# A change to a kernel

A Trainium2 kernel in Tile for eight cores. Each change is traced through the code before it is run; then its result is given, and at the end why.

## The inputs

From the reference program:

~~~python
kernel_name = 'mk_recurrent_d2_jaxref_r8_a46f0c'
~~~

The reference program's inputs, by name, type and shape, before any split over the cores:

~~~text
L0_attn_hidden_states: bfloat16 [8, 512, 256]
L0_attn_Wq: bfloat16 [256, 2048]
L0_attn_Wk: bfloat16 [256, 1024]
L0_attn_Wv: bfloat16 [256, 1024]
L0_attn_Wg: bfloat16 [256, 8]
L0_attn_Wc: bfloat16 [2048, 256]
L0_attn_bc: bfloat16 [256]
L0_ffn_Wr: bfloat16 [32, 256]
L0_ffn_br: bfloat16 [32]
L0_ffn_W1: bfloat16 [32, 128, 256]
L0_ffn_W2: bfloat16 [32, 256, 128]
L0_ffn_Ws1: bfloat16 [256, 256]
L0_ffn_Ws2: bfloat16 [256, 256]
L1_attn_Wu: bfloat16 [256, 256]
L1_attn_bu: bfloat16 [256]
L1_attn_Wv: bfloat16 [256, 256]
L1_attn_bv: bfloat16 [256]
L1_attn_Wg1: bfloat16 [64, 256]
L1_attn_bg1: bfloat16 [64]
L1_attn_Wg2: bfloat16 [256, 64]
L1_attn_bg2: bfloat16 [256]
L1_attn_conv_w: bfloat16 [256, 1, 3]
L1_attn_conv_b: bfloat16 [256]
L1_ffn_w_router: bfloat16 [256, 16]
L1_ffn_we1: bfloat16 [16, 256, 128]
L1_ffn_we3: bfloat16 [16, 256, 128]
L1_ffn_we2: bfloat16 [16, 128, 256]
L1_ffn_ws1: bfloat16 [256, 512]
L1_ffn_ws3: bfloat16 [256, 512]
L1_ffn_ws2: bfloat16 [512, 256]
~~~

## The kernel

This version passes the check below.

~~~python
import contextlib
from concourse import mybir
import concourse.bass as bass
from concourse.masks import make_identity
BF = mybir.dt.bfloat16
F32 = mybir.dt.float32
AF = mybir.ActivationFunctionType
ALU = mybir.AluOpType
AX = mybir.AxisListType
PSUM = bass.MemoryType.PSUM
DRAM = bass.MemoryType.DRAM
def input_shard_spec():
    return {"L0_attn_hidden_states": (("core_a", "core_b", "hbm"), None, None)}
def kernel(tc, ins, outs):
    nc = tc.nc
    V, S, G, T = nc.vector, nc.scalar, nc.gpsimd, nc.tensor
    out = outs[0]
    def evac(eng, dst, src):
        if eng == "V":
            V.tensor_copy(dst, src)
        else:
            S.activation(dst, src, AF.Copy)
    pools = contextlib.ExitStack()
    with (
        tc.tile_pool(name="w", bufs=1) as w,
        tc.tile_pool(name="wk", bufs=2) as wk,
        tc.tile_pool(name="dr", bufs=1, space=DRAM) as dr,
        tc.tile_pool(name="psC", bufs=2, space=PSUM) as psC,
        tc.tile_pool(name="psD", bufs=1, space=PSUM) as psD,
        pools,
    ):
        pj = contextlib.ExitStack()
        psP = pj.enter_context(tc.tile_pool(name="psP", bufs=4, space=PSUM))
        def A(name="A"):
            return psA.tile([128, 1024], F32, tag="A", name=name)
        def C(name="C"):
            return psC.tile([128, 512], F32, tag="C", name=name)
        def D(i, name="D", bf=False):
            return psD.tile([128, 1024] if bf else [128, 512], BF if bf else F32, tag="D%d" % i, name=name)
        def Cb(name="Cb"):
            return psC.tile([128, 1024], BF, tag="C", name=name)
        def W(shape, dt, name, tag=None):
            return w.tile(shape, dt, name=name, tag=tag or name)
        def load(name, shape, ap, tag=None):
            t = W(shape, BF, name, tag)
            nc.sync.dma_start(out=t[:], in_=ap)
            return t
        def load_T(name, src, rows, cols):
            t = W([128, cols // 128, rows], BF, name)
            nc.sync.dma_start_transpose(out=t[:], in_=src[:, :])
            return t
        x_in = ins["L0_attn_hidden_states"]
        xb = load("xb", [128, 4, 256], x_in.rearrange("o (a p) c -> p (o a) c", p=128))
        wg = load("wg", [128, 2, 8], ins["L0_attn_Wg"].rearrange("(k p) n -> p k n", p=128))
        wrT = load_T("wrT", ins["L0_ffn_Wr"], 32, 256)
        br = W([128, 32], BF, "br")
        nc.vector.memset(br[:], 0.0)
        nc.sync.dma_start(out=br[0:1, :], in_=ins["L0_ffn_br"].rearrange("(o n) -> o n", o=1))
        wkv = W([128, 2, 2, 1024], BF, "wkv", "t_kv")
        wkk, wv = wkv[:, 0], wkv[:, 1]
        nc.sync.dma_start(out=wkk, in_=ins["L0_attn_Wk"].rearrange("(k p) n -> p k n", p=128))
        wq = load("wq", [128, 2, 2048], ins["L0_attn_Wq"].rearrange("(k p) n -> p k n", p=128), "t_q")
        nc.sync.dma_start(out=wv, in_=ins["L0_attn_Wv"].rearrange("(k p) n -> p k n", p=128))
        Ld = {}
        Ld["wuT"] = load_T("wuT", ins["L1_attn_Wu"], 256, 256)
        Ld["wvT"] = load_T("wvT", ins["L1_attn_Wv"], 256, 256)
        Ld["wg1T"] = W([128, 2, 128], BF, "wg1T")
        nc.vector.memset(Ld["wg1T"][:, :, 64:128], 0.0)
        nc.sync.dma_start_transpose(out=Ld["wg1T"][:, :, 0:64], in_=ins["L1_attn_Wg1"][:, :])
        wg2 = load("wg2", [128, 2, 64], ins["L1_attn_Wg2"].rearrange("(k p) n -> p k n", p=128))
        cwt = load("cwt", [128, 2, 3], ins["L1_attn_conv_w"].rearrange("(k p) o n -> p k (o n)", p=128))
        b4 = W([128, 5, 2], BF, "b4")
        with nc.allow_non_contiguous_dma(reason="small bias loads"):
            for i, n in enumerate(("L1_attn_bu", "L1_attn_bv", "L1_attn_bg2")):
                nc.sync.dma_start(out=b4[:, i, :], in_=ins[n].rearrange("(k p) -> p k", p=128))
            nc.sync.dma_start(out=b4[:, 4, :], in_=ins["L1_attn_conv_b"].rearrange("(k p) -> p k", p=128))
            nc.sync.dma_start(out=b4[0:64, 3, 0:1], in_=ins["L1_attn_bg1"].rearrange("(p o) -> p o", o=1))
        Ld["wr1"] = load("wr1", [128, 2, 16], ins["L1_ffn_w_router"].rearrange("(k p) n -> p k n", p=128))
        w1T = W([128, 2, 32, 128], BF, "w1T")
        nc.sync.dma_start_transpose(out=w1T[:].rearrange("p k e m -> p k (e m)"),
                                    in_=ins["L0_ffn_W1"].rearrange("e m d -> (e m) d"))
        w2T = W([128, 32, 256], BF, "w2T")
        nc.sync.dma_start_transpose(out=w2T[:].rearrange("p e d -> p (e d)").unsqueeze(1),
                                    in_=ins["L0_ffn_W2"].rearrange("e d m -> (e d) m"))
        ident = W([128, 128], BF, "ident")
        make_identity(nc, ident[:])
        ones1 = W([128, 128], BF, "ones1")
        V.memset(ones1[:], 1.0)
        mhalf = W([128, 4], F32, "mhalf")
        V.memset(mhalf[:], -0.5)
        v = W([128, 4, 8, 129], BF, "v", "t_v")
        V.memset(v[:, :, :, 128:129], 1.0)
        offt = W([8, 1], F32, "offt")
        OFF = 6.906768
        V.memset(offt[:], OFF)
        identf = W([8, 8], F32, "identf")
        make_identity(nc, identf[:])
        lg3 = W([128, 512], BF, "lg3")
        G.memset(lg3[:], 0.0)
        sel = W([128, 8, 128], BF, "sel", "go")
        G.memset(sel[:], 0.0)
        for q in range(2):
            G.affine_select(sel[:], sel[:], pattern=[[-1, 8], [0, 128]], compare_op=ALU.not_equal, fill=1.0,
                            base=-32 * q, channel_multiplier=1)
        zr = W([128, 256], F32, "zr")
        V.memset(zr[:], 0.0)
        warm = W([128, 512], BF, "warm", "t_GA")
        V.memset(warm[:], 0.0)
        class LN:
            def __init__(self, src, a0, dst, nm):
                self.src, self.a0, self.dst = src, a0, dst
                self.st = W([128, 2, 6], F32, nm + "st")
                self.mv = W([128, 2, 2], F32, nm + "mv")
                self.rs = W([128, 2], F32, nm + "rs")
            def stats(self, i):
                V.bn_stats(self.st[:, i, :], self.src[:, self.a0 + i, :])
            def aggr(self):
                for i in range(2):
                    V.bn_aggr(self.mv[:, i, :], self.st[:, i, :])
                V.tensor_scalar(self.rs[:], self.mv[:, :, 1], 1e-5, None, op0=ALU.add)
            def rstd(self):
                G.tensor_tensor(self.rs[:], self.rs[:], mhalf[:, 0:2], op=ALU.pow)
            def norm(self):
                for i in range(2):
                    V.tensor_scalar(self.dst[:, self.a0 + i, :], self.src[:, self.a0 + i, :],
                                    self.mv[:, i, 0:1], self.rs[:, i:i + 1], op0=ALU.subtract, op1=ALU.mult)
        def tr_half(src, a0, p):
            for k in range(2):
                for i in range(2):
                    T.transpose(p[:, k * 256 + i * 128:k * 256 + (i + 1) * 128],
                                src[:, a0 + i, k * 128:(k + 1) * 128], ident[:])
        def tr_evac(eng, dst, off, p):
            evac(eng, dst[:, :, off:off + 256], p[:, 0:512].rearrange("p (k t) -> p k t", k=2))
        def flat(t):
            return t.rearrange("p a b -> p (a b)")
        manual = contextlib.ExitStack()
        manual.enter_context(tc.manual_schedule(engines={
            mybir.EngineType.PE, mybir.EngineType.Activation, mybir.EngineType.DVE, mybir.EngineType.Pool}))
        wp = D(0, "warmp")
        for i in range(13):
            T.matmul(wp[:], warm[:, 0:128], warm[:], start=True, stop=True)
        xn = W([128, 4, 256], BF, "xn", "t_xn")
        xT = W([128, 2, 512], BF, "xT0")
        lns = [LN(xb, 2 * hf, xn, "n0%d" % hf) for hf in range(2)]
        for f in ("stats0", "stats1", "aggr", "rstd", "norm"):
            for ln in lns:
                if f[:-1] == "stats":
                    ln.stats(int(f[-1]))
                else:
                    getattr(ln, f)()
        for hf in range(2):
            p = Cb("xTp")
            tr_half(xn, 2 * hf, p)
            tr_evac("VA"[hf], xT, hf * 256, p)
        ga = W([8, 512], F32, "ga", "sa1")[:]
        gm = W([8, 512], F32, "gm", "x1")[:]
        lg = W([8, 512], F32, "lg")
        ng = W([128, 4, 8], F32, "ng")
        GA = W([128, 8, 384], BF, "GA", "t_GA")
        blkA = ((0, 0, 256, 0), (1, 128, 256, 256))
        blkB = ((0, 256, 512, 0), (1, 256, 512, 256), (2, 256, 512, 512), (3, 384, 512, 768))
        gp = C("gp")
        for k in range(2):
            T.matmul(gp[0:8, :], wg[:, k, :], xT[:, k, :], start=k == 0, stop=k == 1)
        S.activation(ga, gp[0:8, :], AF.Abs, bias=offt[:])
        V.tensor_scalar(gm, gp[0:8, :], OFF, 0.0, op0=ALU.add, op1=ALU.min)
        S.activation(ga, ga, AF.Exp, scale=-1.0)
        S.activation(ga, ga, AF.Ln, bias=1.0)
        def fg_scan():
            V.tensor_tensor_scan(lg[:], gm, ga, 0.0, op0=ALU.add, op1=ALU.subtract)
            V.tensor_copy(lg3[0:8, :], lg[:])
            V.tensor_tensor(lg3[32:40, :], lg[:], lg3[0:8, :], op=ALU.subtract)
        ngp = [None]
        def fg_tr():
            ngp[0] = C("ngp")
            for j in range(4):
                T.transpose(ngp[0][:, j * 8:(j + 1) * 8], lg[:, j * 128:(j + 1) * 128], identf[:])
        def fg_ng():
            V.tensor_scalar(ng[:].rearrange("p a b -> p (a b)"), ngp[0][:, 0:32], -1.0, None, op0=ALU.mult)
        def gates(hf, h, ring):
            Gt, blk = (GA, blkA) if hf == 0 else (Ld["GB"], blkB)
            p = D(ring, "lgp")
            T.matmul(p[:, 0:256], sel[:, h, :], lg3[:, hf * 256:(hf + 1) * 256], start=True, stop=True)
            for (j, t0, t1, o) in blk:
                S.activation(Gt[:, h, o:o + t1 - t0], p[:, t0 - hf * 256:t1 - hf * 256], AF.Exp,
                             bias=ng[:, j, h:h + 1])
                if t0 <= j * 128:
                    m = (j + 1) * 128 - t0
                    d = Gt[:, h, o:o + m]
                    G.affine_select(d, d, pattern=[[1, m]], compare_op=ALU.is_ge, fill=0.0,
                                    base=t0 - j * 128, channel_multiplier=-1)
        xnl = W([128, 4, 256], BF, "xnl", "t_xl")
        xn32 = W([128, 4, 256], F32, "xn32", "t_GB")
        xTl = W([128, 2, 512], BF, "xTl", "t_xTl")
        nb = W([128, 4], F32, "nb")
        def rt_lo(hf):
            mv, rs = lns[hf].mv, lns[hf].rs
            n = nb[:, 2 * hf:2 * hf + 2]
            V.scalar_tensor_tensor(n, mv[:, :, 0], -1.0, rs[:], op0=ALU.mult, op1=ALU.mult)
            for i in range(2):
                a = 2 * hf + i
                G.tensor_scalar(xn32[:, a, :], xb[:, a, :], rs[:, i:i + 1], nb[:, a:a + 1],
                                op0=ALU.mult, op1=ALU.add)
                G.tensor_tensor(xnl[:, a, :], xn32[:, a, :], xn[:, a, :], op=ALU.subtract)
        def rt_tr(hf):
            p = Cb("xTlp")
            tr_half(xnl, 2 * hf, p)
            tr_evac("A", xTl, hf * 256, p)
        sg = W([128, 4, 8, 4], F32, "sg")
        sgf = sg[:].rearrange("p a g e -> p (a g e)")
        def rt_mm():
            rp = C("rp")
            for a in range(4):
                o = rp[:, a * 32:(a + 1) * 32]
                for k in range(2):
                    T.matmul(o, xT[:, k, a * 128:(a + 1) * 128], wrT[:, k, :], start=k == 0, stop=False)
                    T.matmul(o, xTl[:, k, a * 128:(a + 1) * 128], wrT[:, k, :], start=False, stop=False)
                T.matmul(o, ones1[:], br[:], start=False, stop=True)
            S.activation(sgf, rp[:, 0:128], AF.Exp, scale=-1.0)
        t4 = W([128, 32, 6], F32, "t4")
        gw = W([128, 4, 8], F32, "gw")
        m8 = W([128, 4, 8], F32, "m8")
        gk = W([128, 4, 8], F32, "gk")
        ms = W([128, 4, 32], F32, "ms")
        m8b = W([128, 4, 8], F32, "m8b")
        ek = W([128, 4, 32], F32, "ek")
        rsum = W([128, 4], F32, "rsum")
        gate = W([128, 4, 32], BF, "gate")
        gT = W([32, 512], BF, "gT")
        gTd = dr.tile([32, 512], BF, name="gTd")
        def rt_1():
            V.tensor_scalar(sgf, sgf, 1.0, None, op0=ALU.add)
            V.reciprocal(sgf, sgf)
        sg3 = sg[:].rearrange("p a g e -> p (a g) e")
        def rt_2():
            V.tensor_tensor(t4[:, :, 0:3], sg3[:, :, 0:3], sg3[:, :, 1:4], op=ALU.add)
            V.tensor_tensor(t4[:, :, 3:5], sg3[:, :, 0:2], sg3[:, :, 2:4], op=ALU.add)
            V.tensor_tensor(t4[:, :, 5:6], sg3[:, :, 0:1], sg3[:, :, 3:4], op=ALU.add)
            V.reduce_max(gw[:].rearrange("p a g -> p (a g)"), t4[:], axis=AX.X)
        def rt_3():
            for a in range(4):
                V.max(m8[:, a, :], gw[:, a, :])
            V.tensor_tensor(gk[:], gw[:], m8[:, :, 3:4].to_broadcast([128, 4, 8]), op=ALU.is_ge)
            V.tensor_tensor(ms[:].rearrange("p a (g e) -> p (a g) e", e=4), sg3,
                            gk[:].rearrange("p a g -> p (a g)").unsqueeze(2).to_broadcast([128, 32, 4]), op=ALU.mult)
        def rt_4():
            for a in range(4):
                V.max(m8b[:, a, :], ms[:, a, :])
            V.tensor_tensor(ek[:], ms[:], m8b[:, :, 5:6].to_broadcast([128, 4, 32]), op=ALU.is_ge)
            V.tensor_tensor(ms[:], ms[:], ek[:], op=ALU.mult)
        def rt_5():
            V.reduce_sum(rsum[:], ms[:], axis=AX.X)
            V.tensor_scalar(rsum[:], rsum[:], 1e-20, None, op0=ALU.add)
            V.reciprocal(rsum[:], rsum[:])
            V.scalar_tensor_tensor(gate[:], ms[:], 2.5, rsum[:].unsqueeze(2).to_broadcast([128, 4, 32]),
                                   op0=ALU.mult, op1=ALU.mult)
        def load_gates(src, e, hf, parts=1):
            t = wk.tile([128, 16, 256], BF, name="gb")
            d = 16 // parts
            for i in range(0, 16, d):
                nc.sync.dma_start(
                    out=t[:, i:i + d, :],
                    in_=src[e + i:e + i + d, hf * 256:(hf + 1) * 256].unsqueeze(0).to_broadcast([128, d, 256]))
            return t
        gbs = {}
        def rt_6():
            gtp = Cb("gtp")
            for a in range(4):
                T.transpose(gtp[0:32, a * 128:(a + 1) * 128], gate[:, a, :], ident[:])
            V.tensor_copy(gT[:], gtp[0:32, 0:512])
            nc.sync.dma_start(out=gTd[:], in_=gT[:])
            gbs[0, 0] = load_gates(gTd, 0, 0, 4)
            gbs[0, 1] = load_gates(gTd, 16, 0)
        bias = W([128, 5, 2], F32, "bias")
        hb = W([128, 2], F32, "hb")
        cwf = W([128, 2, 3], F32, "cwf")
        wg2T = W([128, 2, 128], BF, "wg2T")
        def l1_const():
            V.tensor_copy(bias[:, 0:3, :], b4[:, 0:3, :])
            V.tensor_copy(bias[:, 4, :], b4[:, 4, :])
            V.tensor_copy(bias[0:64, 3, 0:1], b4[0:64, 3, 0:1])
            V.tensor_scalar(hb[:], bias[:, 2, :], 0.5, None, op0=ALU.mult)
            V.tensor_copy(cwf[:], cwt[:])
            wtp = Cb("wtp")
            for k in range(2):
                T.transpose(wtp[0:64, k * 128:(k + 1) * 128], wg2[:, k, :], ident[:])
            V.memset(bias[64:128, 3, 0:1], 0.0)
            V.memset(wg2T[64:128, :, :], 0.0)
            V.tensor_copy(wg2T[0:64, :, :].rearrange("p a b -> p (a b)"), wtp[0:64, 0:256])
        kT = W([128, 8, 512], BF, "kT", "t_kT")
        qT = W([128, 16, 512], BF, "qT", "sh1")
        def proj(eng, dst, wt, hp):
            for i in range(2):
                p = psP.tile([128, 512], F32, tag="P", name="pj")
                for k in range(2):
                    T.matmul(p[:], wt[:, k, (2 * hp + i) * 128:(2 * hp + i + 1) * 128],
                             xT[:, k, :], start=k == 0, stop=k == 1)
                evac(eng[i], dst[:, 2 * hp + i, :], p[:])
        def proj_v(eng, a):
            for i in range(2):
                p = psP.tile([128, 512], F32, tag="P", name="vp")
                for k in range(2):
                    T.matmul(p[:], xT[:, k, a * 128:(a + 1) * 128],
                             wv[:, k, i * 512:(i + 1) * 512], start=k == 0, stop=k == 1)
                evac(eng[i], v[:, a, 4 * i:4 * i + 4, 0:128], p[:].rearrange("p (h d) -> p h d", d=128))
        def gA(h):
            return lambda: gates(0, h, 1)
        rt_lo(0)
        rt_lo(1)
        tiles = [(proj, kT, wkk, i) for i in range(4)] + [(proj, qT, wq, i) for i in range(8)] + \
            [(proj_v, a) for a in range(4)]
        engs = ["VV", "VV", "AA", "AA"] + ["VA", "VA", "VA", "AA", "VA", "AA", "VA", "AA"] + ["VA"] * 4
        steps = {1: [fg_scan], 3: [fg_tr, fg_ng], 4: [lambda: rt_tr(0)], 5: [lambda: rt_tr(1)], 6: [rt_mm], 7: [rt_1],
                 8: [rt_2, gA(0)], 9: [rt_3], 10: [rt_4], 11: [rt_5, gA(1)], 13: [rt_6], 15: [l1_const]}
        for n, (t, e) in enumerate(zip(tiles, engs)):
            t[0](e, *t[1:])
            for f in steps.get(n, ()):
                f()
        manual.close()
        pj.close()
        psA = pools.enter_context(tc.tile_pool(name="psA", bufs=2, space=PSUM))
        Ld["GB"] = W([128, 8, 896], BF, "GB", "t_GB")
        SC = 1.0 / (128.0 ** 0.5)
        yTs = {}
        def attn_S(hf, h, r):
            p = A("S")
            if hf == 0:
                a = wk.tile([128, 2, 384], BF, name="at0", tag="at", bufs=4)
                for r in range(2):
                    for (j, t0, t1, o) in blkA:
                        T.matmul(p[:, r * 512 + o:r * 512 + o + t1 - t0], kT[:, h, j * 128:(j + 1) * 128],
                                 qT[:, 2 * h + r, t0:t1], start=True, stop=True)
                S.activation(a[:], p[:].rearrange("p (r n) -> p r n", r=2)[:, :, 0:384], AF.Square, scale=SC)
                V.tensor_tensor(a[:], a[:], GA[:, h, :].unsqueeze(1).to_broadcast([128, 2, 384]), op=ALU.mult)
                return [a[:, 0, :], a[:, 1, :]]
            a = wk.tile([128, 896], BF, name="at1", tag="at", bufs=4)
            for (j, t0, t1, o) in blkB:
                T.matmul(p[:, o:o + t1 - t0], kT[:, h, j * 128:(j + 1) * 128],
                         qT[:, 2 * h + r, t0:t1], start=True, stop=True)
            S.activation(a[:], p[:, 0:896], AF.Square, scale=SC)
            V.tensor_tensor(a[:], a[:], Ld["GB"][:, h, :], op=ALU.mult)
            return [a[:]]
        def attn_V(hf, h, a):
            if h == 0:
                yTs[hf] = wk.tile([128, 8, 4, 128], BF, name="yT", bufs=1)
            yT = yTs[hf]
            blk = blkA if hf == 0 else blkB
            yb = wk.tile([128, 2, 2, 128], BF, name="yb", bufs=4)
            rn = wk.tile([128, 2, 2], F32, name="rn")
            for i in range(2):
                it = 2 * hf + i
                p = C("y")
                for r in range(2):
                    for (j, t0, t1, o) in blk:
                        if j > it:
                            continue
                        c = o + it * 128 - t0
                        T.matmul(p[:, r * 129:(r + 1) * 129], a[r][:, c:c + 128], v[:, j, h, :],
                                 start=j == 0, stop=j == it)
                pv = p[:, 0:258].rearrange("p (c d) -> p c d", d=129)
                V.tensor_scalar(rn[:, i, :], pv[:, :, 128], 1e-6, None, op0=ALU.add)
                V.reciprocal(rn[:, i, :], rn[:, i, :])
                V.tensor_tensor(yb[:, i, :, :], pv[:, :, 0:128],
                                rn[:, i, :].unsqueeze(2).to_broadcast([128, 2, 128]), op=ALU.mult)
            nc.sync.dma_start_transpose(out=yT[:, h, :, :], in_=yb[:].rearrange("p i r d -> p (i r d)"))
        def moe0_up(hf, g):
            n = 4 if g < 8 else 2
            p = A("h")
            for i in range(n):
                for k in range(2):
                    l = w1T[:, k, 4 * g + i, :] if g < 8 else Ld["ws1T"][:, k, i * 128:(i + 1) * 128]
                    T.matmul(p[:, i * 256:(i + 1) * 256], l, xT[:, k, hf * 256:(hf + 1) * 256],
                             start=k == 0, stop=k == 1)
            q = wk.tile([128, 1024], BF, name="q", bufs=4)
            r = wk.tile([128, 1024], BF, name="r", bufs=3)
            if hf == 0 and g % 2:
                V.tensor_scalar(r[:, 0:n * 256], p[:, 0:n * 256], 0.0, None, op0=ALU.max)
            else:
                S.activation(r[:, 0:n * 256], p[:, 0:n * 256], AF.Relu)
            V.tensor_tensor(q[:, 0:n * 256], r[:, 0:n * 256], r[:, 0:n * 256], op=ALU.mult)
            if g < 8:
                o = 4 * (g % 4)
                G.tensor_tensor(q[:], q[:], gbs[hf, g // 4][:, o:o + 4, :].rearrange("p a b -> p (a b)"), op=ALU.mult)
            return q
        accs = {}
        def moe0_down(hf, g, q):
            if g == 0:
                accs[hf] = D(hf, "acc")
            acc = accs[hf]
            n = 4 if g < 8 else 2
            for i in range(n):
                for a in range(2):
                    T.matmul(acc[:, a * 256:(a + 1) * 256], q[:, i * 256 + a * 128:i * 256 + (a + 1) * 128],
                             w2T[:, 4 * g + i, :] if g < 8 else Ld["ws2T"][:, i, :],
                             start=g == 0 and i == 0 and a == 0, stop=g == 8 and i == n - 1,
                             skip_group_check=True)
        x1 = W([128, 4, 256], F32, "x1")
        zT = W([128, 2, 514], BF, "zT", "t_xTl")
        xn1 = W([128, 4, 256], BF, "xn1", "t_xl")
        cTd = dr.tile([16, 512], BF, name="cTd")
        cT = W([16, 512], BF, "cT")
        cwp = W([128, 2, 128], BF, "cwp")
        go = W([128, 2, 512], BF, "go")
        kc0 = W([128, 2, 256], F32, "kc0")
        cbs = {}
        def chain(hf):
            sl = wk.tile([128, 2, 256], F32, name="sl", bufs=1)
            ln = LN(x1, 2 * hf, xn1, "n1%d" % hf)
            xh = x1[:, 2 * hf:2 * hf + 2, :]
            if hf == 0:
                S.activation(flat(sl[:]), accs[hf][:], AF.Silu)
                yield
                p = D(hf, "wcp")
            else:
                p = C("wcp")
            def wc_mm(c):
                for h in range(16):
                    T.matmul(p[:, c * 256:(c + 1) * 256], yTs[hf][:, h // 2, 2 * c + h % 2, :], Ld["wc"][:, h, :],
                             start=h == 0, stop=h == 15)
            def resid(c):
                V.tensor_tensor(sl[:, c, :], p[:, c * 256:(c + 1) * 256], sl[:, c, :], op=ALU.mult)
                V.tensor_tensor(x1[:, 2 * hf + c, :], sl[:, c, :], x1[:, 2 * hf + c, :], op=ALU.add)
                ln.stats(c)
            wc_mm(0)
            yield
            if hf == 1:
                S.activation(flat(sl[:]), accs[hf][:], AF.Silu)
            wc_mm(1)
            G.tensor_tensor(xh, sl[:], Ld["bc"][:].unsqueeze(1).to_broadcast([128, 2, 256]), op=ALU.mult)
            G.tensor_tensor(xh, xh, xb[:, 2 * hf:2 * hf + 2, :], op=ALU.add)
            yield
            resid(0)
            if hf == 0:
                yield
            if hf == 0:
                V.memset(zT[:, :, 0:1], 0.0)
                V.memset(cwp[:], 0.0)
                V.memset(zT[:, :, 513:514], 0.0)
            resid(1)
            ln.aggr()
            yield
            ln.rstd()
            yield
            if hf == 0:
                yield
                yield
            ln.norm()
            yield
            p = D(hf, "xTp1", True)
            tr_half(xn1, 2 * hf, p)
            if hf == 0:
                yield
            tr_evac("A", zT, 1 + hf * 256, p)
            yield
            rp = D(hf, "rp1")
            for a in range(2):
                t0 = 1 + (2 * hf + a) * 128
                for k in range(2):
                    T.matmul(rp[:, a * 16:(a + 1) * 16], zT[:, k, t0:t0 + 128], Ld["wr1"][:, k, :],
                             start=k == 0, stop=k == 1)
            yield
            def w2(nm, n=16):
                return wk.tile([128, 2, n], F32, name=nm, bufs=1)
            n8, dd, mk, th = w2("n8", 8), w2("dd"), w2("mk"), w2("th")
            lo = rp[:, 0:32].rearrange("p (a e) -> p a e", a=2)
            for a in range(2):
                V.max(n8[:, a, :], lo[:, a, :])
            V.tensor_tensor(dd[:], lo, n8[:, :, 0:1].to_broadcast([128, 2, 16]), op=ALU.subtract)
            V.tensor_tensor(mk[:], lo, n8[:, :, 3:4].to_broadcast([128, 2, 16]), op=ALU.is_ge)
            yield
            S.activation(th[:], dd[:], AF.Tanh, scale=0.5)
            yield
            V.tensor_scalar(dd[:], th[:], -1.0, 1.0, op0=ALU.mult, op1=ALU.add)
            V.reciprocal(dd[:], dd[:])
            V.scalar_tensor_tensor(dd[:], th[:], 1.0, dd[:], op0=ALU.add, op1=ALU.mult)
            V.tensor_tensor(dd[:], dd[:], mk[:], op=ALU.mult)
            rs1 = wk.tile([128, 2], F32, name="rs1", bufs=1)
            V.reduce_sum(rs1[:], dd[:], axis=AX.X)
            V.reciprocal(rs1[:], rs1[:])
            cw = cwp[:, :, 0:16]
            V.scalar_tensor_tensor(cw, dd[:], 0.8, rs1[:].unsqueeze(2).to_broadcast([128, 2, 16]),
                                   op0=ALU.mult, op1=ALU.mult)
            yield
            ctp = D(hf, "ctp", True)
            for a in range(2):
                T.transpose(ctp[:, a * 128:(a + 1) * 128], cwp[:, a, :], ident[:])
            yield
            h = slice(hf * 256, (hf + 1) * 256)
            V.tensor_copy(cT[:, h], ctp[0:16, 0:256])
            nc.sync.dma_start(out=cTd[:, h], in_=cT[:, h])
            cbs[hf] = load_gates(cTd, 0, hf)
            yield
        def l1_attn(hf):
            def R(nm):
                return D(0, nm) if hf == 0 else C(nm)
            z = zT[:, :, 1 + hf * 256:1 + (hf + 1) * 256]
            p = R("hg")
            for k in range(2):
                T.matmul(p[:, 0:256], Ld["wg1T"][:, k, :], z[:, k, :], start=k == 0, stop=k == 1)
            yield
            hg = wk.tile([128, 256], BF, name="hg", bufs=1)
            S.activation(hg[:], p[:, 0:256], AF.Relu, bias=bias[:, 3, 0:1])
            yield
            p = R("g2")
            for m in range(2):
                T.matmul(p[:, m * 256:(m + 1) * 256], wg2T[:, m, :], hg[:], start=True, stop=True)
            yield
            gt = wk.tile([128, 2, 256], F32, name="gt", bufs=1)
            for m in range(2):
                S.activation(gt[:, m, :], p[:, m * 256:(m + 1) * 256], AF.Tanh, bias=hb[:, m:m + 1], scale=0.5)
            yield
            (G if hf == 0 else V).tensor_scalar(gt[:], gt[:], 1.0, 1.0, op0=ALU.mult, op1=ALU.add)
            uv = []
            for u, wt in enumerate((Ld["wuT"], Ld["wvT"])):
                p = R("uv")
                for m in range(2):
                    for k in range(2):
                        T.matmul(p[:, m * 256:(m + 1) * 256], wt[:, k, m * 128:(m + 1) * 128], z[:, k, :],
                                 start=k == 0, stop=k == 1)
                yield
                uv.append(wk.tile([128, 2, 256], F32, name="uv%d" % u, bufs=1))
                for m in range(2):
                    V.scalar_tensor_tensor(uv[u][:, m, :], p[:, m * 256:(m + 1) * 256], bias[:, u, m:m + 1],
                                           gt[:, m, :], op0=ALU.add, op1=ALU.mult)
                yield
            h = slice(hf * 256, (hf + 1) * 256)
            kc = kc0[:] if hf == 0 else Ld["late"][:, 3, :].rearrange("p (m t) -> p m t", m=2)
            for m in range(2):
                V.tensor_tensor_scan(kc[:, m, :], uv[0][:, m, :], zr[:],
                                     0.0 if hf == 0 else kc0[:, m, 255:256], op0=ALU.add, op1=ALU.add)
            yield
            V.scalar_tensor_tensor(go[:, :, h], kc, 0.25, uv[1][:], op0=ALU.mult, op1=ALU.mult)
            yield
        sa1 = W([128, 4, 256], F32, "sa1")
        cvs = {}
        def l1_conv(hf):
            cv = cvs[hf] = Ld["cv"][:, hf, :, :]
            tp = Ld["late"][:, 0, :].rearrange("p (m t) -> p m t", m=2)
            for k in range(2):
                zs = [zT[:, k, hf * 256 + t:hf * 256 + t + 256] for t in range(3)]
                ws = [cwf[:, k, t:t + 1] for t in range(3)]
                G.tensor_scalar(tp[:, 0, :], zs[0], ws[0], bias[:, 4, k:k + 1], op0=ALU.mult, op1=ALU.add)
                G.tensor_scalar(tp[:, 1, :], zs[1], ws[1], 1.0, op0=ALU.mult, op1=ALU.mult)
                G.tensor_tensor(tp[:, 0, :], tp[:, 0, :], tp[:, 1, :], op=ALU.add)
                G.tensor_scalar(tp[:, 1, :], zs[2], ws[2], 1.0, op0=ALU.mult, op1=ALU.mult)
                G.tensor_tensor(cv[:, k, :], tp[:, 0, :], tp[:, 1, :], op=ALU.add)
            yield
        def l1_mix(hf):
            cv = cvs[hf]
            p = C("s1p")
            for c in range(2):
                o = p[:, c * 256:(c + 1) * 256]
                for k in range(2):
                    T.matmul(o, go[:, k, (2 * hf + c) * 128:(2 * hf + c + 1) * 128], Ld["wuT"][:, k, :],
                             start=k == 0, stop=False, skip_group_check=True)
                for k in range(2):
                    T.matmul(o[:, k * 128:(k + 1) * 128], cv[:, k, c * 128:(c + 1) * 128], ident[:],
                             start=False, stop=k == 1, skip_group_check=True)
            yield
            evac("A", flat(sa1[:, 2 * hf:2 * hf + 2, :]), p[:])
            yield
        def moe1_up(t0, n, g):
            ne = 512 // n
            g = order1[n][g]
            z = zT[:, :, 1 + t0:1 + t0 + n]
            p = A("ab")
            sh = g * ne >= 16
            for u in range(2):
                for i in range(ne):
                    x = g * ne + i - (16 if sh else 0)
                    for k in range(2):
                        l = (Ld["s1"], Ld["s3"])[u][:, k, x * 128:(x + 1) * 128] if sh else (Ld["e1"], Ld["e3"])[u][:, x, k, :]
                        T.matmul(p[:, u * 512 + i * n:u * 512 + (i + 1) * n], l, z[:, k, :],
                                 start=k == 0, stop=k == 1)
            r = wk.tile([128, 2, 512], BF, name="r1", tag="r", bufs=3)
            S.activation(r[:, 0, :], p[:, 0:512], AF.Silu)
            S.activation(r[:, 1, :], p[:, 512:1024], AF.Copy, scale=0.2 if sh else 1.0)
            return r
        def moe1_mul(t0, n, g, r):
            ne = 512 // n
            g = order1[n][g]
            q = wk.tile([128, 512], BF, name="q1", tag="q", bufs=4)
            if g * ne < 16:
                c = t0 % 256
                a = r[:, 0, :].rearrange("p (e t) -> p e t", e=ne)
                V.tensor_tensor(a, a, cbs[t0 // 256][:, ne * g:ne * (g + 1), c:c + n], op=ALU.mult)
            V.tensor_tensor(q[:], r[:, 1, :], r[:, 0, :], op=ALU.mult)
            return q
        order1 = {256: list(range(10)), 128: [4, 0, 1, 2, 3]}
        def moe1_down(t0, n, g, q):
            ne = 512 // n
            first, last = g == 0, g == 20 // ne - 1
            g = order1[n][g]
            if first:
                accs["l1", t0] = D(1 if t0 == 256 else 0, "bcc")
            acc = accs["l1", t0]
            for i in range(ne):
                x = g * ne + i
                for a in range(n // 128):
                    o = i * n + a * 128
                    T.matmul(acc[:, a * 256:(a + 1) * 256], q[:, o:o + 128],
                             Ld["e2"][:, x, :] if x < 16 else Ld["s2"][:, x - 16, :],
                             start=first and i == 0 and a == 0, stop=last and i == ne - 1, skip_group_check=True)
        def l1_tail(t0, n):
            acc = accs["l1", t0]
            a0, na = t0 // 128, n // 128
            sl = Ld["late"][:, 2 if t0 == 256 else 1, :].rearrange("p (c d) -> p c d", c=2)
            mine = wk.tile([128, 512], BF, name="mine", tag="yb", bufs=4)
            for c in range(na):
                S.activation(sl[:, c, :], acc[:, c * 256:(c + 1) * 256], AF.Silu)
            yield
            for c in range(na):
                V.tensor_tensor(sl[:, c, :], sl[:, c, :], sa1[:, a0 + c, :], op=ALU.mult)
                V.tensor_tensor(mine[:, c * 256:(c + 1) * 256], sl[:, c, :], x1[:, a0 + c, :], op=ALU.add)
            ev = Ld["every"][:, a0 * 2048:(a0 + na) * 2048].rearrange("p (r f) -> p r f", r=8)
            with tc.collective(replica_groups=[list(range(8))], shared_outs=[ev], sems=1) as cc:
                (recv,) = cc.sems
                inc = cc.remote_dma_broadcast_einops(ev, mine[:, 0:na * 256], remote_sem=recv, repeat="R p f -> S p R f")
                cc.wait_inc(recv, inc, acquire=[ev])
            for c in range(na):
                a = a0 + c
                nc.sync.dma_start(out=out[:, a * 128:(a + 1) * 128, :].rearrange("r p c -> p r c"),
                                  in_=ev.rearrange("p r (a c) -> p r a c", a=na)[:, :, c, :])
            yield
        Ld["wc"] = W([128, 16, 256], BF, "wc")
        def load_wc():
            nc.sync.dma_start(out=Ld["wc"][:], in_=ins["L0_attn_Wc"].rearrange("(h p) n -> p h n", p=128))
            Ld["bc"] = load("bc", [128, 256], ins["L0_attn_bc"].rearrange("(o n) -> o n", o=1).to_broadcast([128, 256]))
        def load_ws():
            Ld["ws1T"] = load_T("ws1T", ins["L0_ffn_Ws1"], 256, 256)
            Ld["ws2T"] = load_T("ws2T", ins["L0_ffn_Ws2"], 256, 256)
        def load_e13(i):
            if i == 0:
                Ld["e1"] = W([128, 16, 2, 128], BF, "e1", "t_q")
                Ld["e3"] = W([128, 16, 2, 128], BF, "e3", "t_kv")
            for m in ("e1", "e3"):
                src = ins["L1_ffn_w" + m]
                for k in range(2):
                    nc.sync.dma_start(out=Ld[m][:, 4 * i:4 * i + 4, k, :],
                                      in_=src[4 * i:4 * i + 4, k * 128:(k + 1) * 128, :].rearrange("e p h -> p e h"))
        def load_e2():
            Ld["e2"] = W([128, 16, 256], BF, "e2", "t_GA")
            nc.sync.dma_start(out=Ld["e2"][:], in_=ins["L1_ffn_we2"].rearrange("e p d -> p e d"))
        def load_ss():
            ss = W([128, 3, 1024], BF, "ss", "t_v")
            Ld["s1"] = ss[:, 0, :].rearrange("p (k n) -> p k n", k=2)
            Ld["s3"] = ss[:, 1, :].rearrange("p (k n) -> p k n", k=2)
            Ld["s2"] = ss[:, 2, :].rearrange("p (k n) -> p k n", k=4)
            for i, k in ((1, 2), (3, 2), (2, 4)):
                nc.sync.dma_start(out=Ld["s%d" % i], in_=ins["L1_ffn_ws%d" % i].rearrange("(k p) n -> p k n", p=128))
            Ld["every"] = W([128, 8192], BF, "every", "sh1")
            Ld["late"] = W([128, 4, 512], F32, "late", "t_kT")
            Ld["cv"] = W([128, 2, 2, 256], BF, "cv", "t_GB")
        def gb_load(hf, i):
            gbs[hf, i] = load_gates(gTd, 16 * i, hf)
        items = [("0", hf, g) for hf in range(2) for g in range(9)]
        items += [("1", 0, 256, g) for g in range(10)]
        items += [("1", 256, 128, g) for g in range(5)] + [("1", 384, 128, g) for g in range(5)]
        N = len(items)
        at, qs, rs = {}, {}, {}
        live = []
        def pump():
            if live:
                try:
                    next(live[0])
                except StopIteration:
                    live.pop(0)
                    pump()
        def values(n):
            if 0 <= n < N and items[n][0] == "0" and items[n][2] < 8:
                attn_V(items[n][1], items[n][2], at.pop(n))
        def down(n):
            if 0 <= n < N:
                it = items[n]
                if it[0] == "0":
                    moe0_down(it[1], it[2], qs.pop(n))
                else:
                    moe1_down(it[1], it[2], it[3], qs.pop(n))
        manual = contextlib.ExitStack()
        manual.enter_context(tc.manual_schedule(engines={mybir.EngineType.SP}))
        late = {"c": chain(1), "a": l1_attn(1), "v0": l1_conv(0), "v1": l1_conv(1), "m0": l1_mix(0), "m1": l1_mix(1),
                "t0": l1_tail(0, 256), "t1": l1_tail(256, 128), "t2": l1_tail(384, 128)}
        plan = {
            (19, 0): "c", (19, 1): "c", (20, 0): "c", (20, 1): "c", (21, 0): "c", (22, 0): "c", (23, 0): "c",
            (23, 1): "c a", (24, 0): "c a v0", (24, 1): "c", (25, 0): "a v1", (25, 1): "c a", (26, 0): "c a",
            (26, 1): "a", (27, 0): "a", (27, 1): "a", (28, 0): "a", (28, 1): "a m0", (29, 0): "m0", (29, 1): "t0", (31, 0): "t0", (31, 1): "m1",
            (32, 0): "m1", (34, 1): "t1", (36, 0): "t1", (N + 1, 1): "t2 t2"}
        def hops(n, k):
            for g in plan.get((n, k), "").split():
                next(late[g])
        for n in range(N + 2):
            it = items[n] if n < N else None
            if n == 2:
                load_wc()
            if n == 4:
                load_ws()
            if n in (3, 5, 7, 9):
                load_e13((n - 3) // 2)
            if n == 19:
                load_ss()
            if n == 5:
                gb_load(1, 0)
            if n == 9:
                gb_load(1, 1)
                load_e2()
            if n == 18:
                while live:
                    pump()
                manual.close()
                manual.enter_context(tc.manual_schedule(engines={
                    mybir.EngineType.PE, mybir.EngineType.Activation, mybir.EngineType.DVE, mybir.EngineType.Pool,
                    mybir.EngineType.SP}))
            if it is not None and it[0] == "0":
                _, hf, g = it
                if g < 8:
                    at[n] = attn_S(hf, g, 0)
                if n < 6:
                    gates(0, n + 2, 1)
                if 3 <= n < 11:
                    gates(1, n - 3, 1)
                qs[n] = moe0_up(hf, g)
                pump()
                values(n - 1)
                pump()
                if g < 8 and hf == 1:
                    at[n] += attn_S(hf, g, 1)
                pump()
                down(n - 2)
            else:
                if it is not None:
                    rs[n] = moe1_up(it[1], it[2], it[3])
                values(n - 1)
                if n - 1 in rs:
                    qs[n - 1] = moe1_mul(*items[n - 1][1:], rs.pop(n - 1))
                hops(n, 0)
                down(n - 2)
                hops(n, 1)
            if n == 10:
                live += [chain(0), l1_attn(0)]
        manual.close()
~~~

## The check

Each version is built for the chip and then run in the instruction-level simulator with its race detector on. The run must end, and the outputs must be finite and agree with the reference within bounds. A version can fail by a data race, a semaphore race, a deadlock, NaN or inf, wrong values, a read of memory that it has not written, or a refusal by the build. The simulator fills memory that was never written with NaN and refuses most reads of bytes that still belong to an earlier tile. Tile gives a tile its slot at its first write; tiles of one tag take their slots in the order in which the code first writes them, while other ready work may be reordered; a deadlock over slots is found when the kernel is built.

## Change 1, to the kernel above

~~~diff
--- before.py
+++ after.py
@@ -184,11 +184,10 @@
             for (j, t0, t1, o) in blk:
                 S.activation(Gt[:, h, o:o + t1 - t0], p[:, t0 - hf * 256:t1 - hf * 256], AF.Exp,
                              bias=ng[:, j, h:h + 1])
-                if t0 <= j * 128:
-                    m = (j + 1) * 128 - t0
-                    d = Gt[:, h, o:o + m]
-                    G.affine_select(d, d, pattern=[[1, m]], compare_op=ALU.is_ge, fill=0.0,
-                                    base=t0 - j * 128, channel_multiplier=-1)
+            o = 0 if hf == 0 else 512
+            d = Gt[:, h, o:o + 384].rearrange("p (b t) -> p b t", t=128)[:, 0:3:2, :]
+            G.affine_select(d, d, pattern=[[0, 2], [1, 128]], compare_op=ALU.is_ge, fill=0.0, base=0,
+                            channel_multiplier=-1)
         xnl = W([128, 4, 256], BF, "xnl", "t_xl")
         xn32 = W([128, 4, 256], F32, "xn32", "t_GB")
         xTl = W([128, 2, 512], BF, "xTl", "t_xTl")
@@ -347,6 +346,7 @@
             blk = blkA if hf == 0 else blkB
             yb = wk.tile([128, 2, 2, 128], BF, name="yb", bufs=4)
             rn = wk.tile([128, 2, 2], F32, name="rn")
+            pv = []
             for i in range(2):
                 it = 2 * hf + i
                 p = C("y")
@@ -357,10 +357,11 @@
                         c = o + it * 128 - t0
                         T.matmul(p[:, r * 129:(r + 1) * 129], a[r][:, c:c + 128], v[:, j, h, :],
                                  start=j == 0, stop=j == it)
-                pv = p[:, 0:258].rearrange("p (c d) -> p c d", d=129)
-                V.tensor_scalar(rn[:, i, :], pv[:, :, 128], 1e-6, None, op0=ALU.add)
-                V.reciprocal(rn[:, i, :], rn[:, i, :])
-                V.tensor_tensor(yb[:, i, :, :], pv[:, :, 0:128],
+                pv.append(p[:, 0:258].rearrange("p (c d) -> p c d", d=129))
+                V.tensor_scalar(rn[:, i, :], pv[i][:, :, 128], 1e-6, None, op0=ALU.add)
+            V.reciprocal(rn[:], rn[:])
+            for i in range(2):
+                V.tensor_tensor(yb[:, i, :, :], pv[i][:, :, 0:128],
                                 rn[:, i, :].unsqueeze(2).to_broadcast([128, 2, 128]), op=ALU.mult)
             nc.sync.dma_start_transpose(out=yT[:, h, :, :], in_=yb[:].rearrange("p i r d -> p (i r d)"))
         def moe0_up(hf, g):
@@ -716,8 +717,8 @@
                     at[n] = attn_S(hf, g, 0)
                 if n < 6:
                     gates(0, n + 2, 1)
-                if 3 <= n < 11:
-                    gates(1, n - 3, 1)
+                if 6 <= n < 14:
+                    gates(1, n - 6, 1)
                 qs[n] = moe0_up(hf, g)
                 pump()
                 values(n - 1)
~~~

### Trace

1. The diff, hunk by hunk.
 - `gates`: the per-block `affine_select` becomes one call over a strided view of `Gt[:, h, o:o + 384]`, on Pool, in `GA` (384 wide) or `Ld["GB"]` (896 wide).
 - `attn_V`, start: `pv = []`.
 - `attn_V`, body: both psC tiles (`tag="C"`, bufs=2) stay live together; one `reciprocal` covers all of `rn` [128,2,2]; the two multiplies into `yb` come last.
 - Main loop: `gates(1, n - 3, 1)` for n in 3..10 becomes `gates(1, n - 6, 1)` for n in 6..13. It touches `GB` rows, and PSUM tag D1 through `D(ring, "lgp")` with ring 1.

2. The mask view. For hf=0, `blkA` has j=0 with t0=0, o=0, m=128, and j=1 with t0=128, o=256, m=128. The old selects covered columns 0:128 and 256:384. The new view from o=0 has three blocks of 128 and `0:3:2` takes blocks 0 and 2, which are the same columns. For hf=1, j=0 and j=1 fail `t0 <= j * 128` (256 against 0 and 128). For j=2, o=512; for j=3, t0=384 and o=768. The new view 512:896, blocks 0 and 2, gives 512:640 and 768:896, inside the 896 columns.

3. The mask values. The old base was `t0 - j * 128`, which is 0 in all four masked blocks. The new `base=0` with pattern `[[0, 2], [1, 128]]` and multiplier -1 keeps t - p >= 0 in each block. The unmasked columns between them (128:256, or 640:768) are skipped, as before. Both exponentials that write those columns come ahead of the select and share its tile, so Tile orders them. The operands are SBUF only, so the PSUM ban on GpSimd is not touched. The first hunk preserves the mask.

4. The C ring. Do two live `y` tiles starve each other? In the item loop up to n=17, the only users of tag C are the `attn_V` calls: `chain(0)` and `l1_attn(0)` take `D(0, ...)`, and `C("wcp")` starts with `chain(1)` at n=19. The sequence is y0, y1, y0, y1 with two slots. y1's matmuls need only the slot of the previous call's y1, which its own final multiply frees. No reader of y0 must finish before y1 can be written. The last `attn_V` is `values(16)` at n=17, before any other C tile. This ring does not block.

5. The normaliser values. `rn[:, 0, :]` and `rn[:, 1, :]` are each written by a `tensor_scalar` before the joint `reciprocal`, so no unwritten element is read. `pv[i]` refers to its own PSUM tile. Each multiply has one PSUM tensor input and one SBUF input, and the Trainium skill's PSUM page allows a VectorE instruction at most one tensor input from PSUM, so this is legal. No fault here.

6. Order of the moved gates by data. `GB[:, h]` is written at n = h + 6 and read by `attn_S(1, h, 0)` at n = h + 9. First: h=0 written at n=6, read at n=9. Middle: h=4 written at 10, read at 13. Last: h=7 written at 13, read at 16. The data order in the code is right, and h covers 0..7.

7. The D1 slot under the moved gates. `psD` has bufs=1, and each `gates` call takes `D(1, "lgp")`, tag D1. Who else takes D1? `moe0_down` does `if g == 0: accs[hf] = D(hf, "acc")`, so hf=1 takes tag D1. Its item is n=9, so `down(n - 2)` reaches it at the end of n=11. In the earlier version the last gate was h=7 at n=10, ahead of that accumulator. Now n=11 issues h=5 ahead of `down(9)`, but n=12 issues h=6 and n=13 issues h=7 after the accumulator's first write. Tiles of one tag are first written in code order, so lgp for h=6 must wait until `accs[1]` is released.

8. When is `accs[1]` released? Its accumulation ends with `moe0_down(1, 8)`, item 17, at `down(17)` in n=19. Its reader is the Silu in `chain(1)`, `S.activation(flat(sl[:]), accs[hf][:], AF.Silu)`, in the second hop of that generator. The plan has `(19, 0): "c"` and `(19, 1): "c"`, so the Silu is issued at (19, 1), after `down(17)`.

9. Can that accumulator finish without gates h=6 and h=7? The experts do not read `GB`, so their data alone does not close a cycle. The order does. At n=18 a manual schedule begins that covers PE, Activation, DVE, Pool and SP, and fixes program order. In n=19 the code runs `hops(n, 0)`, then `down(n - 2)`, then `hops(n, 1)`. The first hop of `chain(1)` issues `wc_mm(0)` on PE, a loop over h in 0..15 reading `yTs[hf][:, h // 2, ...]`. It therefore needs all eight heads, 6 and 7 included.

10. Following those heads back: `yTs[1][:, 6]` comes from `attn_V(1, 6)`, which reads the probabilities after `V.tensor_tensor(a[:], a[:], Ld["GB"][:, h, :], ...)`. That reads `GB[:, 6]`, written by the exponential over lgp for h=6, which needs the D1 slot.

11. The circle is closed: lgp(h=6) waits for release of `accs[1]`; the release waits for the Silu at (19, 1) and for `down(17)`; on PE in manual order `down(17)` stands behind `wc_mm(0)`; `wc_mm(0)` waits for `yTs[1]` heads 6 and 7; those wait for `GB[:, 6]`, hence for lgp(h=6).

12. Could the scheduler escape by writing lgp before the accumulator? Reordering is free for other ready work, but first writes within a tag follow code order, and n=12 comes after the `down(9)` of n=11. Could a second D1 buffer absorb it? `psD` is opened with `bufs=1`, so there is none. Could the accumulator be freed earlier by `chain(0)`? That generator reads `accs[0]`, on D0. No exit remains.

13. Weighing. The mask hunk and the normaliser hunk hold by the counts above. The shifted gate loop puts two lgp tiles behind a single-slot accumulator whose release depends on them, on every schedule. A slot cycle of this kind is found when the kernel is built, before any value is computed, so the forecast is a deadlock.

Verdict before the run: it deadlocks (chance of passing: 3 in 100).

### Result

The version deadlocked.

~~~text
concourse.bass_interp.DeadlockException: Deadlock detected!
Tile ss_1665 (needed by I-1666, InstDMACopy from kernel.py::651) is waiting for a slot of tag 't_v' of pool 'w' (bufs=1); all of that tag's slots are held by v_157.
Tile lgp_1204 (needed by I-1205, InstMatmult from kernel.py::183) is waiting for a slot of tag 'D1' of pool 'psD' (bufs=1); all of that tag's slots are held by acc_1187.
Tile go_516 (needed by I-1641, InstTensorScalarPtr from kernel.py::533) is waiting for a slot of tag 'go' (without tag= or offset=, a tile's tag is its name) of pool 'w' (bufs=1); all of that tag's slots are held by sel_168.
If the tiles on a line above must be live at the same time, raise bufs= for their tag or give some of them another tag.
Core 0, ins I-1206, InstActivation from kernel.py::185 deadlocked waiting for instruction I-1205, InstMatmult from kernel.py::183 to complete in instruction I-1206
Core 0, ins I-1207, InstActivation from kernel.py::185 deadlocked waiting for instruction I-1206, InstActivation from kernel.py::185 to start in instruction I-1207
Core 0, ins I-1208, InstActivation from kernel.py::185 deadlocked waiting for instruction I-1207, InstActivation from kernel.py::185 to start in instruction I-1208
Core 0, ins I-1210, InstTensorScalarAffineSelect from kernel.py::189 deadlocked waiting for instruction I-1208, InstActivation from kernel.py::185 to complete in instruction I-1210
Core 0, ins I-1210, InstTensorScalarAffineSelect from kernel.py::189 deadlocked waiting for instruction I-1209, InstActivation from kernel.py::185 to complete in instruction I-1210
Core 0, ins I-1287, InstMatmult from kernel.py::183 deadlocked waiting for instruction I-1205, InstMatmult from kernel.py::183 to start in instruction I-1287
Core 0, ins I-1288, InstActivation from kernel.py::185 deadlocked waiting for instruction I-1287, InstMatmult from kernel.py::183 to complete in instruction I-1288
Core 0, ins I-1289, InstActivation from kernel.py
~~~

## Trying a fix

Step 11 found this circle: `lgp_1204` waits at `kernel.py::183` for `D1`, held by `acc_1187`. The first eight gates must precede `down(9)`. Keeping the start at n=6 and issuing heads 5, 6 and 7 at n=11 supplies that; no PSUM bank need be added.

~~~diff
--- before.py
+++ after.py
@@ -718,6 +718,7 @@
                 if n < 6:
                     gates(0, n + 2, 1)
-                if 6 <= n < 14:
-                    gates(1, n - 6, 1)
+                if 6 <= n < 12:
+                    for h in range(n - 6, n - 5 if n < 11 else 8):
+                        gates(1, h, 1)
                 qs[n] = moe0_up(hf, g)
                 pump()
~~~

Items 6 to 10 issue heads 0 to 4, and item 11 issues 5, 6 and 7 before `down(9)` first writes `accs[1]`. Each `lgp` is released by its exponentials, which need nothing from that accumulator. Head h is still written before item h + 9 reads it. The burst reuses one slot three times and adds no space. A second fault hidden in the mask view or the paired `y` tiles is the remaining, small risk. Chance of passing: 93 in 100.

The patched version passed the check.

The run confirms that the build ends and the simulated check passes; the patched version was not run on a chip. "The first eight gates" is inexact: what must precede `down(9)` is all eight calls for hf=1, and six `gates(0, ...)` calls in the loop also take the tag. The patch cures the fault but gives up the places of heads 6 and 7 at n=12 and n=13. Taking their `lgp` from tag C is another place, untested.

## Why change 1 failed

The deciding rule, that tiles of one tag are first written in code order, is stated with the check. Before the change, h=7 came at n=10, so each `gates` call had taken and freed the single slot before the long-lived accumulator claimed it at n=11.

On a chip. The build stops while the instructions are being ordered, so no program exists and nothing reaches a chip.

The trace in hindsight. The forecast was right. Step 7 decided it, and steps 8 to 11 hold. Recounted for the failing version: `GB` row h written at n = h + 6 and first read at n = h + 9, mask columns 512:640 and 768:896, and the last `attn_V` at n=17 all hold.

The patched version keeps the merged mask and the two live `y` tiles, so the doubts of steps 2 to 5 are settled as far as the check goes, though no run tested either hunk alone. Step 12's claim that no exit remains is borne out by the reported deadlock.

To carry over. When a loop that takes a single-slot PSUM tag is moved later, find the first trip at which a long-lived tile takes that tag, and check whether releasing that tile depends on trips that now come after it.
